# A change to a kernel

A Trainium2 kernel in raw Bass. Each change is traced through the code before it is run; then its result is given, and at the end why.

## The inputs

From the reference program:

~~~python
kernel_name = 'mk_flamingo_gated_d1_seqx_r2_73ea10'
~~~

The reference program's inputs, by name, type and shape:

~~~text
x: float32 [4, 1024, 512]
ctx_2048: float32 [4, 1024, 1024]
mask_BxS2_fk1: float32 [4, 1024]
g_xattn: float32 [1]
g_ffn: float32 [1]
L0_xattn_W_src: float32 [1024, 1024]
L0_xattn_b_src: float32 [1024]
L0_xattn_W_tgt: float32 [512, 512]
L0_xattn_b_tgt: float32 [512]
L0_xattn_W_out: float32 [512, 1024]
L0_xattn_b_out: float32 [512]
L0_ffn_w1: float32 [2048, 512]
L0_ffn_conv_w: float32 [2048, 1, 3]
L0_ffn_conv_b: float32 [2048]
L0_ffn_w2: float32 [512, 2048]
~~~

## The kernel

This version passes the check below. Parts that the changes do not touch are left out, as marked.

~~~python
from contextlib import ExitStack
import concourse.bass as bass
from concourse import mybir
F32 = mybir.dt.float32
F32R = mybir.dt.float32r
BF16 = mybir.dt.bfloat16
ALU = mybir.AluOpType
ACT = mybir.ActivationFunctionType
AX = mybir.AxisListType
P = 128
B, S, D, SRC = 4, 1024, 512, 1024
H, HD = 8, 64
HID = 2048
NT = S // P
KD, KS, KH = D // P, SRC // P, HID // P
CH = 512
NCH = B * S // CH
CT = CH // P
PAIRS = H // 2
MAGIC = 12582912.0
MASKED = -(2.0 ** 120)
LN_EPS = 1e-5
ds = bass.ds
def flamingo_gated_block(nc, x, ctxT, mask, mask_cols, g_x, g_f, wsT, bk_cols, b_v, wtT, bq_cols, woT, b_out,
                         w1T, conv_w, conv_b, w2T, ident_d, sum_d, ones_d, out):
    kd = nc.dram_tensor("k_split", (B * H, 2, HD, S), F32).ap()
    qd = nc.dram_tensor("q_split", (B * H, 2, HD, S), F32).ap()
    vd = nc.dram_tensor("v_split", (B * S, H, 2, HD), F32).ap()
    base_d = nc.dram_tensor("base", (B * S, D), F32).ap()
    x2_d = nc.dram_tensor("x2", (B * S, D), F32).ap()
    w1q_d = nc.dram_tensor("w1_ternary", (D, HID), BF16).ap()
    w2q_d = nc.dram_tensor("w2_ternary", (HID, D), BF16).ap()
    with ExitStack() as ctx:
        used = {"at": 16512}
        def sb(name, shape, dt):
            size = 2 if dt == BF16 else 4
            for n in shape[1:]:
                size *= n
            t = nc.alloc_sbuf_tensor_at(name, shape, dt, offset=used["at"])
            used["at"] += (size + 31) // 32 * 32
            return t
        def sem(name):
            return ctx.enter_context(nc.semaphore(name))
        ps = ctx.enter_context(nc.psum_tensor("ps", [P, 8, 512], F32))
        ident = sb("ident", [P, P], F32)
        identb = sb("identb", [P, P], BF16)
        sumid = sb("sumid", [P, HD], F32)
        ones = sb("ones", [P, P], F32)
        cst = sb("cst", [P, 16], F32)
        gate_x, gate_f, eps = cst[:, 0:1], cst[:, 1:2], cst[:, 2:3]
        graw = cst[:, 4:6]
        wmean, wscale = cst[:, 6:8], cst[:, 8:10]
        deq2 = cst[:, 10:11]
        deq1 = cst[:, 11:12]
        bq = sb("bq", [P, PAIRS], F32)
        bk = sb("bk", [P, PAIRS], F32)
# ... lines 57 to 62 stand in the diff
        wsh = sb("wsh", [P, KS, 2 * D], F32R)
        wsl = sb("wsl", [P, KS, 2 * D], F32R)
        WSTAGE = used["at"]
        wstage = sb("wstage", [P, 2, 1024], F32)
        wraw = sb("wraw", [P, 2, 1024], F32)
        maskb = sb("maskb", [P, CH], F32)
# ... lines 69 to 71 left out
        TOP_AB = used["at"]
# ... lines 73 to 81 left out
        stats = sb("stats", [P, CT, 6], F32)
        mv = sb("mv", [P, CT, 2], F32)
        rstd = sb("rstd", [P, 2, CT], F32)
        TOP_A = used["at"]
        CRAW = (229344 - 4 * KS * CH) // 32 * 32
        assert TOP_A <= CRAW
        used["at"] = CRAW
# ... lines 89 to 95 stand in the diff
        used["at"] = WSTAGE
        bv = sb("bv", [P, D], F32)
        vf = sb("vf", [P, D], F32)
        wtb = sb("wtb", [P, 2, 1024], BF16)
        used["at"] = PERSIST
# ... lines 101 to 135 stand in the diff
        amax = sb("amax", [P, NT], F32)
        asc = sb("asc", [P, NT], F32)
        adq = sb("adq", [P, NT], F32)
        hmax = sb("hmax", [P, KH, NT], F32)
# ... lines 140 to 145 stand in the diff
        sp_wstage = [sem(f"sp_wstage{i}") for i in range(2)]
        pool_split = sem("pool_split")
        sp_xa = [sem(f"sp_xa{i}") for i in range(2)]
        sp_maska = sem("sp_maska")
        sp_wraw = sem("sp_wraw")
        sp_q_out = [sem(f"sp_q_out{i}") for i in range(2)]
# ... lines 152 to 156 left out
        dve_a = sem("dve_a")
        act_a = sem("act_a")
        pe_at = sem("pe_at")
        pe_aq = sem("pe_aq")
        pe_ab = sem("pe_ab")
        pe_wsum = sem("pe_wsum")
# ... lines 163 to 165 left out
        sp_k_out = [sem(f"sp_k_out{i}") for i in range(2)]
        sp_v_out = [sem(f"sp_v_out{i}") for i in range(2)]
        sp_wq_out = sem("sp_wq_out")
        sp_bconst = sem("sp_bconst")
        act_ch = sem("act_ch")
        dve_cl = sem("dve_cl")
        dve_b = sem("dve_b")
        act_b = sem("act_b")
        pe_bk = sem("pe_bk")
        pe_bv = sem("pe_bv")
        sp_kq = [sem(f"sp_kq{i}") for i in range(2)]
        sp_vv = [sem(f"sp_vv{i}") for i in range(2)]
        sp_mask_c = sem("sp_mask_c")
# ... lines 179 to 186 left out
        act_th = sem("act_th")
        dve_tl = sem("dve_tl")
# ... lines 189 to 198 left out
        sp_xn_in = sem("sp_xn_in")
# ... lines 200 to 202 left out
        dve_tick = sem("dve_tick")
        dve_ln = sem("dve_ln")
        act_ln = sem("act_ln")
# ... lines 206 to 224 left out
        A_DVE_N = n
        A_ACT = {name: i + 1 for i, name in enumerate([f"th{k}" for k in range(KD)] + [f"qh{m}" for m in range(PAIRS)])}
        A_ACT_N = len(A_ACT)
        B_DVE = {}
# ... lines 229 to 234 left out
        B_DVE_N = n
# ... lines 236 to 240 left out
        LN_DVE, LN_DVE_N = counts([f"stat{i}" for i in range(NT)] + [f"aggr{i}" for i in range(NT)] + ["rstd"]
# ... lines 242 to 244 left out
        LN_ACT, LN_ACT_N = counts(["std", "row"] + [f"xT{i}" for i in range(NT // 2)])
# ... lines 246 to 270 left out
        N_FAST = 4
# ... lines 272 to 277 left out
        def _(sp):
# ... lines 279 to 303 left out
            def a_stores(b, half):
                c = b * 2 + half
                for m in range(PAIRS):
                    sl = m % 2
# ... lines 308 to 322 left out
            nxt = [N_FAST]
            for b in range(B):
                for half in range(2):
# ... lines 326 to 336 left out
                    sp.dma_start(base_d[ds(c * CH, CH), :].rearrange("(j p) d -> p j d", p=P), lna[:]).then_inc(sp_base_out, 16)
            def load_craw(b, half):
                sp.dma_start(craw[:], ctxT[ds(b, 1), :, half * CH:(half + 1) * CH].rearrange("a (k p) s -> p (a k) s", p=P)).then_inc(sp_craw, 16)
            def load_maskb(b, half):
                sp.dma_start(maskb[:], mask[ds(b, 1), half * CH:(half + 1) * CH].broadcast_to([P, CH])).then_inc(sp_maskk, 16)
# ... lines 342 to 347 stand in the diff
                    sp.wait_ge(dve_cl, c * KS + 2 * KS)
                    sp.sem_inc(sp_tick, 1)
                    load_craw(b + 1, half)
                for m in range(PAIRS):
                    sl = m % 2
                    sp.wait_ge(act_b, c * B_ACT_N + B_ACT[f"kh{m}"])
                    sp.sem_inc(sp_tick, 1)
                    sp.wait_ge(dve_b, c * B_DVE_N + B_DVE[f"kl{m}"])
                    sp.sem_inc(sp_tick, 1)
                    for w, t in ((0, kqh), (1, kql)):
                        for e in range(2):
                            sp.dma_start(kd[ds(b * H + 2 * m + e, 1), w, :, half * CH:(half + 1) * CH].rearrange("a d s -> (a d) s"),
                                         t[e * HD:(e + 1) * HD, sl, :].bitcast(F32)).then_inc(sp_k_out[sl], 16)
                if not (last and half):
                    load_maskb(b + half, 1 - half)
                for j in range(CT):
                    sp.wait_ge(dve_b, c * B_DVE_N + B_DVE[f"vl{j}"])
                    sp.sem_inc(sp_tick, 1)
                    sp.dma_start(vd[ds(c * CH + j * P, P)], vst[:, j % 2].bitcast(F32)).then_inc(sp_v_out[j % 2], 16)
                sp.wait_ge(dve_b, c * B_DVE_N + B_DVE["wb1"])
                sp.sem_inc(sp_tick, 1)
                for i, dst in enumerate((w1q_flat, w2q_flat)):
                    sp.dma_start(dst[ds(c * P, P), :], wtb[:, i, :]).then_inc(sp_wq_out, 16)
                if not (last and half):
                    load_wraw(c + 1)
# ... lines 373 to 377 left out
            sp.wait_ge(sp_base_out, 16 * NCH + 16)
            sp.wait_ge(pe_ab, NCH * CT + CT)
            sp.dma_start(maskc[:], mask_cols).then_inc(sp_bconst, 16)
            for sl in range(2):
                sp.sem_inc(sp_v_out[sl], 16)
            sp.wait_ge(dve_cl, KS)
            load_craw(0, 1)
# ... lines 385 to 404 stand in the diff
                    sp.wait_ge(pe_s, (hd - 1) * NT)
                    sp.sem_inc(sp_tick, 1)
                    load_kq(hd, slot)
# ... lines 408 to 415 stand in the diff
                sp.dma_start(bx[:], base_d[ds(b * S, S), :].rearrange("(j p) d -> p j d", p=P)).then_inc(sp_bx, 16)
                if not last:
                    sp.wait_ge(dve_mbias, b + 1)
                    sp.sem_inc(sp_tick, 1)
                    load_mask(b + 1)
                with sp.Fori(1, PAIRS) as pi:
                    load_pair(b, pi)
                if not last:
                    load_pair(b + 1, 0)
                sp.wait_ge(dve_x2, b * NT + NT + 1)
# ... lines 426 to 444 stand in the diff
                sp.dma_start(x2[:], x2_d[ds(b * S, S), :].rearrange("(j p) d -> p j d", p=P)).then_inc(sp_x2_in, 16)
            def store(b):
                sp.wait_ge(dve_d, b * D_DVE_N + D_DVE_N)
# ... lines 448 to 454 stand in the diff
                sp.sem_inc(sp_tick, 1)
                load_xn(b + 1)
                store(b)
            store_load(B - 1)
            store(B - 1)
            sp.wait_ge(sp_out, 16 * B + 16)
        @block.gpsimd
        def _(pool):
            for i in range(N_FAST, N_SPLIT):
# ... lines 464 to 467 left out
                nc.gpsimd.tensor_tensor(lo, stage(i, hi), hi.bitcast(F32), ALU.subtract).then_inc(pool_split, 1)
        T_CREDIT = 8
        PV_CREDIT = 10
# ... lines 471 to 476 stand in the diff
                               accum_out=rsum[:, i % 8:i % 8 + 1]).then_inc(act_p, 1)
            def evac(q, qi):
                act.wait_ge(pe_pv, q + PV_CREDIT + 1)
                act.wait_ge(pe_r, q + 1)
                act.activation(ot[:, qi % 2, :], ps[:, 6 + qi % 2, 0:256], ACT.Copy).then_inc(act_ot, 1)
            act.sem_inc(pe_r, 2)
            def pair(b, pi, first, last, end):
                g0, q0 = b * STEPS + pi * (2 * NT), b * (STEPS // 2) + pi * NT
                for k in range(2 * NT):
                    qi = k // 2
                    if k % 2 == 0:
                        act.wait_ge(pe_pv, q0 + qi + PV_CREDIT - 1)
                    for u in range(2):
                        act.wait_ge(pe_t, 2 * g0 + T_CREDIT + 2 * k + u + 1)
                        act.activation(pth[:, qi % 2, 4 * u:4 * u + 4, (k % 2) * P:(k % 2 + 1) * P],
                                       ps[:, 4 + u, :].rearrange("p (j t) -> p j t", j=4), ACT.Copy).then_inc(act_th, 1)
                    if not (last and k + EXP_AHEAD >= 2 * NT):
                        exp(g0 + k + EXP_AHEAD, k + EXP_AHEAD)
# ... lines 495 to 506 stand in the diff
                    pair(b, pi, False, False, False)
                pair(b, PAIRS - 1, False, True, end)
                for i in range(NT):
# ... lines 510 to 515 stand in the diff
            with act.Fori(0, B - 1) as b:
                batch(b, False)
            batch(B - 1, True)
        @block.scalar
        def _(act):
            def std(c):
                act.wait_ge(dve_af, c * AF_DVE_N + AF_DVE[f"aggr{CT - 1}"])
                act.activation(rstd[:, 0, :], mv[:, :, 1], ACT.Sqrt, bias=eps).then_inc(act_std, 1)
# ... lines 524 to 553 left out
            def split_hi(c, slot):
                act.wait_ge(sp_craw, c * 16 + 16)
                act.wait_ge(pe_bv, c * CT + 4)
                for k in range(KS):
                    act.activation(chh[:, slot, k, :], craw[:, k, :], ACT.Copy).then_inc(act_ch, 1)
            def b_chunk(b, half, last):
                c = b * 2 + half
                if not last:
                    split_hi(c + 1, 1 - half)
                for m in range(PAIRS):
                    act.wait_ge(dve_b, c * B_DVE_N + B_DVE[f"k{m}"])
                    act.wait_ge(sp_k_out[m % 2], c * 128 + 64 * (m // 2) + 64)
                    act.activation(kqh[:, m % 2, :], kq[:, m % 2, :], ACT.Copy).then_inc(act_b, 1)
                for j in range(CT):
                    act.wait_ge(dve_b, c * B_DVE_N + B_DVE[f"v{j}"])
# ... lines 569 to 577 stand in the diff
            for half in range(2):
                b_chunk(B - 1, half, half == 1)
            c_act(act)
            def ln_std(b):
                act.wait_ge(dve_ln, b * LN_DVE_N + LN_DVE[f"aggr{NT - 1}"])
                act.activation(rs2[:, 0, :], mv2[:, :, 1], ACT.Sqrt, bias=eps).then_inc(act_ln, 1)
# ... lines 584 to 590 left out
            def ffn(b, nxt):
# ... lines 592 to 598 left out
                def integers(i):
                    act.wait_ge(dve_d, dn + D_DVE[f"sc{i}"])
                    if i >= 2:
                        act.wait_ge(pe_ht, b * NT + i - 1)
                    act.activation(hi8[:, i % 2, :], hT[:, i, :], ACT.Copy, bias=-MAGIC).then_inc(act_d, 1)
# ... lines 604 to 611 left out
                for i in range(NT):
# ... lines 613 to 617 left out
                    act.activation(hq[:, i % 2].rearrange("p j t -> p (j t)"),
                                   ps[:, 4 + 2 * (i % 2):6 + 2 * (i % 2), :].rearrange("p a t -> p (a t)").bitcast(BF16), ACT.Copy).then_inc(act_d, 1)
                    if nxt and i == 1:
                        ln_std(b + 1)
                    if nxt and i == NT - 2:
                        ln_row(b + 1)
# ... lines 624 to 636 stand in the diff
                dve.wait_ge(pe_t, 2 * g + T_CREDIT - 6)
                dve.sem_inc(dve_tick, 1)
                dve.tensor_tensor_reduce(out=pr[:, i % 4, :], in0=ps[:, 2 * (i % 2):2 * (i % 2) + 2, :].rearrange("p a t -> p (a t)"),
                                         in1=mbias[:], scale=-1.0 / HD ** 0.5, scalar=3.0e38, op0=ALU.add, op1=ALU.min,
                                         accum_out=nmax[:, i % 4:i % 4 + 1]).then_inc(dve_s, 1)
            def inverse(q, qi):
                dve.wait_ge(act_p, 2 * q + 2)
                dve.wait_ge(dve_upd, q + 1)
                dve.reciprocal(rinv[:, qi % 2, :], rsum[:, 2 * (qi % 4):2 * (qi % 4) + 2]).then_inc(dve_rinv, 1)
            def update(q, hh, qi):
                dve.wait_ge(dve_rinv, q + 1)
                dve.wait_ge(pe_r, q + 2 + 1)
                dve.tensor_tensor(upd[:, 2 * (qi % 4):2 * (qi % 4) + 2, ds(hh * HD, HD)],
                                  ps[:, 6 + qi % 2, 256:256 + 2 * HD].rearrange("p (a d) -> p a d", a=2),
                                  rinv[:, qi % 2, :].unsqueeze(2).broadcast_to([P, 2, HD]), ALU.mult).then_inc(dve_upd, 1)
            def bias(b):
# ... lines 653 to 655 left out
            def pair(b, pi, first, last, end):
                g0, q0, h0 = b * STEPS + pi * (2 * NT), b * (STEPS // 2) + pi * NT, pi * 2
                for k in range(2 * NT):
# ... lines 659 to 666 left out
                    qi = k // 2 - 2
                    if not (first and k < 4):
                        if k % 2 == 0:
                            inverse(q0 + qi, qi)
                        else:
                            update(q0 + qi, h0 + (qi // 4), qi)
# ... lines 673 to 684 stand in the diff
                    pair(b, pi, False, False, False)
                pair(b, PAIRS - 1, False, True, end)
                dve.wait_ge(sp_bx, b * 16 + 16)
                for i in range(NT):
                    dve.wait_ge(act_uh, b * NT + i + 1)
                    dve.tensor_tensor(utl[:, i % 2], ps[:, 4 + i % 2, :].rearrange("p (k t) -> p k t", k=KD),
# ... lines 691 to 696 stand in the diff
                dve.scalar_tensor_tensor(out=bx[:, i, :], in0=ps[:, 6 + i % 2, :], scalar=gate_x, in1=bx[:, i, :],
                                         op0=ALU.mult, op1=ALU.add).then_inc(dve_x2, 1)
            dve.sem_inc(dve_upd, 2)
            dve.sem_inc(dve_x2, 1)
            bias(0)
# ... lines 702 to 707 left out
        def _(dve):
# ... lines 709 to 727 left out
            def a_chunk(b, slot, last):
# ... lines 729 to 738 left out
                for i in range(2):
                    dve.tensor_reduce(wabs[:, i, ds(c, 1)], wraw[:, i, :], AX.X, ALU.add,
                                      apply_absolute_value=True).then_inc(dve_a, 1)
# ... lines 742 to 760 left out
            for i in range(N_FAST):
                dve.wait_ge(act_wh, i + 1)
                dve.tensor_tensor(splits[i][2], stage(i, splits[i][1]), splits[i][1].bitcast(F32), ALU.subtract).then_inc(dve_wl, 1)
            dve.wait_ge(act_const, 1)
            dve.tensor_scalar(bo[:], bo[:], gate_x, None, ALU.mult).then_inc(dve_const, 1)
            dve.wait_ge(dve_const, 2)
            with dve.Fori(0, B - 1) as b:
                for slot in range(2):
# ... lines 769 to 784 stand in the diff
                    dve.wait_ge(act_ch, c * KS + k + 1)
                    dve.tensor_tensor(chl[:, slot, k, :], craw[:, k, :], chh[:, slot, k, :].bitcast(F32), ALU.subtract).then_inc(dve_cl, 1)
            def b_chunk(b, half, last):
                c = b * 2 + half
                dn, an = c * B_DVE_N, c * B_ACT_N
                if not last:
                    split_lo(c + 1, 1 - half)
                dve.wait_ge(sp_maskk, c * 16 + 16)
                for m in range(PAIRS):
                    dve.wait_ge(pe_bk, c * PAIRS + m + 1)
                    if m >= 2:
                        dve.wait_ge(dve_b, dn + B_DVE[f"kl{m - 2}"])
                    dve.scalar_tensor_tensor(out=kq[:, m % 2, :], in0=ps[:, m, :], scalar=bk[:, m:m + 1], in1=maskb[:],
                                             op0=ALU.add, op1=ALU.mult).then_inc(dve_b, 1)
                    dve.wait_ge(act_b, an + B_ACT[f"kh{m}"])
                    dve.wait_ge(dve_b, dn + B_DVE[f"k{m}"])
                    dve.tensor_tensor(kql[:, m % 2, :], kq[:, m % 2, :], kqh[:, m % 2, :].bitcast(F32), ALU.subtract).then_inc(dve_b, 1)
                for j in range(CT):
                    dve.wait_ge(pe_bv, c * CT + 8 + j + 1)
                    dve.tensor_tensor(vf[:], ps[:, 4 + j, :], bv[:], ALU.add).then_inc(dve_b, 1)
                    dve.wait_ge(act_b, an + B_ACT[f"vh{j}"])
                    dve.wait_ge(dve_b, dn + B_DVE[f"v{j}"])
                    dve.scalar_tensor_tensor(out=vst[:, j % 2, :, 1, :], in0=vf[:].rearrange("p (h d) -> p h d", h=H),
                                             scalar=maskc[:, ds(c * CT + j, 1)], in1=vst[:, j % 2, :, 0, :].bitcast(F32),
                                             op0=ALU.mult, op1=ALU.subtract).then_inc(dve_b, 1)
                    dve.wait_ge(dve_b, dn + B_DVE[f"vl{j}"])
                    if j % 2 == 0:
                        ternary(c, j // 2)
            def ternary(c, i):
                if i == 0:
                    dve.wait_ge(sp_wraw2, c * 32 + 32)
                    dve.wait_ge(sp_wq_out, c * 32 + 16)
                dve.tensor_scalar(wraw[:, i, :], wraw[:, i, :], wscale[:, i:i + 1], MAGIC, ALU.mult, ALU.add).then_inc(dve_b, 1)
                dve.wait_ge(dve_b, c * B_DVE_N + B_DVE[f"wr{i}"])
# ... lines 819 to 874 stand in the diff
                    dve.wait_ge(dve_d, dn + D_DVE[name])
                def scaled(j):
                    dve.wait_ge(pe_h, b * KH + j + 1)
                    if j >= 2:
                        done(f"c2{j - 2}")
                    dve.tensor_tensor(gp[:, j % 2, 1:S + 1], ps[:, 2 * (j % 2):2 * (j % 2) + 2, :].rearrange("p a t -> p (a t)"),
                                      row[:], ALU.mult).then_inc(dve_d, 1)
# ... lines 882 to 907 left out
                dve.reciprocal(hsc[:], hm[:]).then_inc(dve_d, 1)
                done("hrec")
                dve.tensor_scalar(hsc[:], hsc[:], 127.0, None, ALU.mult).then_inc(dve_d, 1)
                dve.tensor_scalar(hdq[:], hm[:], deq2, None, ALU.mult).then_inc(dve_d, 1)
                done("hdq")
# ... lines 913 to 919 stand in the diff
                    if i + 3 < NT:
                        round_up(i + 3)
                    if i + 2 < NT:
                        steps[i + 2]()
                    dve.wait_ge(pe_o, b * NT + i + 1)
                    dve.scalar_tensor_tensor(out=x2[:, i, :], in0=ps[:, i % 2, :], scalar=hdq[:, i:i + 1], in1=x2[:, i, :],
                                             op0=ALU.mult, op1=ALU.add).then_inc(dve_d, 1)
# ... lines 927 to 933 stand in the diff
            ffn(B - 1, False)
        def split_mm(pe, acc, lhs, rhs, n):
# ... lines 936 to 941 left out
        def c_pe(pe):
            def score(g, k, wait):
                sl, i = (k // NT) % 2, k % NT
                if wait:
                    pe.wait_ge(dve_s, g - 1)
                for t in range(2):
                    acc = ps[:, 2 * (k % 2) + t, :]
                    pe.matmul(acc, qqh[:, sl, i * P:(i + 1) * P], kk[:, sl, t * 512:(t + 1) * 512], start=True, stop=False)
                    last = pe.matmul(acc, qql[:, sl, i * P:(i + 1) * P], kk[:, sl, t * 512:(t + 1) * 512], start=False, stop=True)
                last.then_inc(pe_s, 1)
# ... lines 952 to 959 left out
            def product(q, qi, half):
                sl = (qi // 4) % 2
# ... lines 962 to 970 left out
            def back(q, qi):
                pe.wait_ge(act_ot, q + 1)
                for i in range(2):
                    last = pe.matmul(ps[:, 6 + qi % 2, 256 + i * HD:256 + (i + 1) * HD], ot[:, qi % 2, i * P:(i + 1) * P], sumid[:],
                                     start=True, stop=True)
                last.then_inc(pe_r, 1)
            def pair(b, pi, first, last, end):
                g0, q0 = b * STEPS + pi * (2 * NT), b * (STEPS // 2) + pi * NT
                def product_of(k):
                    if k % NT == 2:
                        sl = (k // NT) % 2
# ... lines 982 to 985 left out
                def score_of(k):
                    if k == NT:
                        pe.wait_ge(sp_kq[1], (b * PAIRS + pi) * 80 + 80)
                    if k == 2 * NT:
                        pe.wait_ge(sp_kq[0], (b * PAIRS + pi) * 80 + 160)
                    score(g0 + k, k % (2 * NT), True)
                for k in range(2 * NT):
# ... lines 993 to 995 left out
                    if not (last and k + S_AHEAD >= 2 * NT):
                        score_of(k + S_AHEAD)
                    if not (first and k < 2):
                        product_of(k)
                if last:
# ... lines 1001 to 1014 stand in the diff
                        pe.wait_ge(dve_ul, b * NT + i - 1)
                    for k in range(KD):
                        last = pe.transpose(ps[:, 4 + i % 2, k * P:(k + 1) * P], upd[:, i, k * P:(k + 1) * P], ident[:])
# ... lines 1018 to 1036 left out
            pe.sem_inc(pe_t, T_CREDIT)
            pe.sem_inc(pe_pv, PV_CREDIT)
            pe.sem_inc(dve_tl, 2)
            pe.wait_ge(pool_split, POOL_ALL)
# ... lines 1041 to 1046 stand in the diff
        @block.tensor
        def _(pe):
            def turn(c):
                pe.wait_ge(dve_af, c * AF_DVE_N + AF_DVE_N)
                for k in range(KD):
# ... lines 1052 to 1054 left out
            def a_chunk(c, first, last):
                for k in range(KD):
                    pe.wait_ge(dve_a, c * A_DVE_N + A_DVE[f"tl{k}"])
                    for m in range(PAIRS):
# ... lines 1059 to 1064 left out
                        if k == KD - 1:
                            mm.then_inc(pe_aq, 1)
                if not last:
                    turn(c + 1)
                if first:
                    pe.wait_ge(dve_wl, N_FAST)
                for j in range(CT):
                    pe.wait_ge(dve_a, c * A_DVE_N + A_DVE[f"q{j}"])
# ... lines 1073 to 1078 stand in the diff
            a_chunk(0, True, False)
            with pe.Fori(1, NCH - 1) as c:
# ... lines 1081 to 1089 stand in the diff
                for m in range(PAIRS):
                    if not first:
# ... lines 1092 to 1097 stand in the diff
                    split_mm(pe, ps[:, 4 + j, :], lambda k: (chh[:, half, k, j * P:(j + 1) * P], chl[:, half, k, j * P:(j + 1) * P]),
                             lambda k: (wsh[:, k, D:2 * D], wsl[:, k, D:2 * D]), KS).then_inc(pe_bv, 1)
            for half in range(2):
                b_chunk(0, half, half == 0)
# ... lines 1102 to 1108 stand in the diff
                for t in range(2):
                    last = pe.matmul(ps[:, 2 + t, :], ones[:], diag[:, 4 * t:4 * t + 4, :], start=True, stop=True)
                last.then_inc(pe_row, 1)
            def ln_turn(b, u):
                pe.wait_ge(dve_ln, b * LN_DVE_N + LN_DVE[f"xi{2 * u + 1}"])
# ... lines 1114 to 1122 left out
            def ffn(b, nxt):
                dn, an = b * D_DVE_N, b * D_ACT_N
                def first(j):
# ... lines 1126 to 1217 left out
~~~

## The check

Each version is built for the chip and then run in the instruction-level simulator with its race detector on. The run must end, and the outputs must be finite and agree with the reference within bounds. A version can fail by a data race, a semaphore race, a deadlock, NaN or inf, wrong values, a read of memory that it has not written, or a refusal by the build. The simulator fills memory that was never written with NaN and refuses most reads of bytes that still belong to an earlier tile. The race detector takes semaphore waits and drains, with what follows from them, as order. Queue order serves between TensorE's matmuls and transposes, except in the row-tile case below; on another engine it does not order a compute instruction's write after an earlier compute instruction's read, whatever the distance. It also counts as data races, when nothing orders them, two engines on one PSUM bank and 32-partition quadrant, reads included; two matmuls from different row tiles of one tiling mode into one bank and quadrant; and two Pool instructions in which different Q7 cores both read or both write the same 16 partitions, the cores being counted from each operand's start partition. A wait on an engine's compute instruction covers its earlier compute instructions. Most reads of SBUF or PSUM bytes last written under another tensor's name are refused, padding included.

## Change 1, to the kernel above

~~~diff
--- before.py
+++ after.py
@@ -57,6 +57,7 @@
         convw = sb("convw", [P, KH, 3], F32)
         convb = sb("convb", [P, KH], F32)
         wabs = sb("wabs", [P, 2, 8], F32)
+        WO2 = used["at"]
         wo2h = sb("wo2h", [P, KD, D], F32R)
         wo2l = sb("wo2l", [P, KD, D], F32R)
         PERSIST = used["at"]
@@ -89,7 +90,9 @@
         craw = sb("craw", [P, KS, CH], F32)
         used["at"] = TOP_AB
         chh = sb("chh", [P, 2, KS, CH], F32R)
+        CHL = used["at"]
         chl = sb("chl", [P, 2, KS, CH], F32R)
+        CHUNK_END = used["at"]
         vst = sb("vst", [P, 2, H, 2, HD], F32R)
         maskc = sb("maskc", [P, NCH * CT], F32)
         assert used["at"] <= CRAW
@@ -101,35 +104,57 @@
         w1q = sb("w1q", [P, KD, HID], BF16)
         w2q = sb("w2q", [P, KH, D], BF16)
         TOP_W = used["at"]
+        SLOT = 4 * KS * CH
+        used["at"] = TOP_AB
         kk = sb("kk", [P, 2, S], F32R)
         qqh = sb("qqh", [P, 2, S], F32R)
+        used["at"] = CHL
         qql = sb("qql", [P, 2, S], F32R)
+        VV = used["at"]
         vv = sb("vv", [P, 2, NT, 2 * HD], F32R)
+        used["at"] = TOP_AB + SLOT
+        upd = sb("upd", [P, NT, D], F32)
+        used["at"] = CHL + SLOT
+        bx = sb("bx", [P, NT, D], F32)
+        XN = used["at"]
+        used["at"] = MASK = XN + 4 * NT * D
+        assert CRAW <= MASK
         mraw = sb("mraw", [P, S], F32)
         mbias = sb("mbias", [P, S], F32)
+        D_SMALL = used["at"]
+        used["at"] = TOP_W
         pr = sb("pr", [P, 4, S], F32)
+        pth = sb("pth", [P, 2, NT, 256], F32R)
+        ptl = sb("ptl", [P, 2, NT, 256], F32R)
+        ot = sb("ot", [P, 2, 256], F32)
+        uth = sb("uth", [P, 2, KD, P], F32R)
+        utl = sb("utl", [P, 2, KD, P], F32R)
         nmax = sb("nmax", [P, 4], F32)
         rsum = sb("rsum", [P, 8], F32)
         rinv = sb("rinv", [P, 2, 2], F32)
-        pth = sb("pth", [P, 2, NT, 256], F32R)
-        ptl = sb("ptl", [P, 2, NT, 256], F32R)
-        ot = sb("ot", [P, 2, 256], F32)
-        upd = sb("upd", [P, NT, D], F32)
-        uth = sb("uth", [P, 2, KD, P], F32R)
-        utl = sb("utl", [P, 2, KD, P], F32R)
-        bx = sb("bx", [P, NT, D], F32)
+        assert used["at"] <= TOP_AB
         used["at"] = TOP_W
+        hT = sb("hT", [P, NT, HID], F32)
+        xi = sb("xi", [P, NT, D], BF16)
+        diag = sb("diag", [P, NT, P], F32)
+        assert used["at"] <= TOP_AB + SLOT
+        used["at"] = TOP_AB + SLOT
+        gp = sb("gp", [P, 2, S + 2], F32)
+        row = sb("row", [P, S], F32)
+        assert used["at"] <= CHL
+        used["at"] = CHL
+        xiT = sb("xiT", [P, KD, S], BF16)
+        used["at"] = VV
+        h = sb("h", [P, 2, S], F32)
+        used["at"] = CHL + SLOT
+        x2 = sb("x2t", [P, NT, D], F32)
+        used["at"] = XN
         xn = sb("xn", [P, NT, D], F32)
-        x2 = sb("x2t", [P, NT, D], F32)
-        xi = sb("xi", [P, NT, D], BF16)
-        xiT = sb("xiT", [P, KD, S], BF16)
-        row = sb("row", [P, S], F32)
-        diag = sb("diag", [P, NT, P], F32)
-        gp = sb("gp", [P, 2, S + 2], F32)
-        h = sb("h", [P, 2, S], F32)
-        hT = sb("hT", [P, NT, HID], F32)
+        used["at"] = WO2
         hi8 = sb("hi8", [P, 2, HID], BF16)
         hq = sb("hq", [P, 2, KH, P], BF16)
+        assert used["at"] <= PERSIST
+        used["at"] = D_SMALL
         st2 = sb("st2", [P, NT, 6], F32)
         mv2 = sb("mv2", [P, NT, 2], F32)
         rs2 = sb("rs2", [P, 2, NT], F32)
@@ -140,6 +165,7 @@
         hm = sb("hm", [P, NT], F32)
         hsc = sb("hsc", [P, NT], F32)
         hdq = sb("hdq", [P, NT], F32)
+        assert used["at"] <= 229344
         sp_const = sem("sp_const")
         act_const = sem("act_const")
         dve_const = sem("dve_const")
@@ -342,6 +368,15 @@
             def load_wraw(c):
                 for i, src in enumerate((w1_flat, w2_flat)):
                     sp.dma_start(wraw[:, i, :], src[ds(c * P, P), :]).then_inc(sp_wraw2, 16)
+            def load_kq(hd, slot):
+                sp.dma_start(kk[:, slot, :].bitcast(F32), kd[ds(hd, 1)].rearrange("a w d s -> (a w d) s")).then_inc(sp_kq[slot], 16)
+                for w, t in ((0, qqh), (1, qql)):
+                    for e in range(2):
+                        sp.dma_start(t[e * HD:(e + 1) * HD, slot, :].bitcast(F32), qd[ds(hd, 1), w].rearrange("a d s -> (a d) s")).then_inc(sp_kq[slot], 16)
+            def load_vv(b, hh, slot):
+                sp.dma_start(vv[:, slot].bitcast(F32), vd[ds(b * S, S), ds(hh, 1)].rearrange("(j p) a w d -> p j (a w d)", p=P)).then_inc(sp_vv[slot], 16)
+            def load_mask(b):
+                sp.dma_start(mraw[:], mask[ds(b, 1), :].broadcast_to([P, S])).then_inc(sp_mask_c, 16)
             def b_chunk(b, half, last):
                 c = b * 2 + half
                 if not last:
@@ -385,20 +420,24 @@
             with sp.Fori(0, B - 1) as b:
                 for half in range(2):
                     b_chunk(b, half, False)
-            for half in range(2):
-                b_chunk(B - 1, half, True)
+            b_chunk(B - 1, 0, True)
             for sl in range(2):
-                sp.wait_ge(sp_k_out[sl], 64 + 16 * 4 * 2 * NCH)
-                sp.wait_ge(sp_v_out[sl], 16 + 16 * 2 * NCH)
+                sp.wait_ge(sp_q_out[sl], 64 + 128 * NCH)
+                sp.wait_ge(sp_k_out[sl], 64 + 128 * (NCH - 1))
+                sp.wait_ge(sp_v_out[sl], 16 + 32 * (NCH - 1))
+            sp.wait_ge(pe_bv, (NCH - 1) * CT + 8)
+            sp.wait_ge(dve_cl, NCH * KS)
+            load_kq(0, 0)
+            load_mask(0)
+            load_vv(0, 0, 0)
+            load_kq(1, 1)
+            load_vv(0, 1, 1)
+            b_chunk(B - 1, 1, True)
+            for sl in range(2):
+                sp.wait_ge(sp_k_out[sl], 64 + 128 * NCH)
+                sp.wait_ge(sp_v_out[sl], 16 + 32 * NCH)
             sp.wait_ge(sp_wq_out, 16 + 32 * NCH)
             sp.wait_ge(pe_bv, NCH * CT + 8)
-            def load_kq(hd, slot):
-                sp.dma_start(kk[:, slot, :].bitcast(F32), kd[ds(hd, 1)].rearrange("a w d s -> (a w d) s")).then_inc(sp_kq[slot], 16)
-                for w, t in ((0, qqh), (1, qql)):
-                    for e in range(2):
-                        sp.dma_start(t[e * HD:(e + 1) * HD, slot, :].bitcast(F32), qd[ds(hd, 1), w].rearrange("a d s -> (a d) s")).then_inc(sp_kq[slot], 16)
-            def load_vv(b, hh, slot):
-                sp.dma_start(vv[:, slot].bitcast(F32), vd[ds(b * S, S), ds(hh, 1)].rearrange("(j p) a w d -> p j (a w d)", p=P)).then_inc(sp_vv[slot], 16)
             def load_pair(b, pi):
                 for slot in range(2):
                     hd = b * H + pi * 2 + slot
@@ -408,8 +447,8 @@
                     sp.wait_ge(pe_pv, hd * 4 + 6)
                     sp.sem_inc(sp_tick, 1)
                     load_vv(b, pi * 2 + slot, slot)
-            def load_mask(b):
-                sp.dma_start(mraw[:], mask[ds(b, 1), :].broadcast_to([P, S])).then_inc(sp_mask_c, 16)
+            def load_xn(b):
+                sp.dma_start(xn[:], x2_d[ds(b * S, S), :].rearrange("(j p) d -> p j d", p=P)).then_inc(sp_xn_in, 16)
             def sp_batch(b, last):
                 sp.wait_ge(sp_x2_out, 16 * b + 16)
                 sp.sem_inc(sp_tick, 1)
@@ -426,19 +465,13 @@
                 sp.sem_inc(sp_tick, 1)
                 sp.dma_start(x2_d[ds(b * S, S), :].rearrange("(j p) d -> p j d", p=P), bx[:]).then_inc(sp_x2_out, 16)
             sp.sem_inc(sp_x2_out, 16)
-            load_kq(0, 0)
-            load_mask(0)
-            load_vv(0, 0, 0)
-            load_kq(1, 1)
-            load_vv(0, 1, 1)
             sp.dma_start(w1q[:], w1q_d.rearrange("(k p) o -> p k o", p=P)).then_inc(sp_ffw, 16)
             sp.dma_start(w2q[:], w2q_d.rearrange("(k p) o -> p k o", p=P)).then_inc(sp_ffw, 16)
             with sp.Fori(0, B - 1) as b:
                 sp_batch(b, False)
+            load_xn(0)
             sp_batch(B - 1, True)
             sp.wait_ge(sp_x2_out, 16 * B + 16)
-            def load_xn(b):
-                sp.dma_start(xn[:], x2_d[ds(b * S, S), :].rearrange("(j p) d -> p j d", p=P)).then_inc(sp_xn_in, 16)
             def store_load(b):
                 sp.wait_ge(sp_out, 16 * b + 16)
                 sp.sem_inc(sp_tick, 1)
@@ -448,7 +481,6 @@
                 sp.sem_inc(sp_tick, 1)
                 sp.dma_start(out[ds(b * S, S), :].rearrange("(j p) d -> p j d", p=P), x2[:]).then_inc(sp_out, 16)
             sp.sem_inc(sp_out, 16)
-            load_xn(0)
             with sp.Fori(0, B - 1) as b:
                 store_load(b)
                 sp.wait_ge(dve_ln, b * LN_DVE_N + LN_DVE_N)
@@ -471,6 +503,9 @@
         STEPS = NT * H
         S_AHEAD, MAX_AHEAD, EXP_AHEAD = 4, 3, 2
         def c_act(act):
+            def ln_std(b):
+                act.wait_ge(dve_ln, b * LN_DVE_N + LN_DVE[f"aggr{NT - 1}"])
+                act.activation(rs2[:, 0, :], mv2[:, :, 1], ACT.Sqrt, bias=eps).then_inc(act_ln, 1)
             def exp(g, i):
                 act.wait_ge(dve_s, g + 1)
                 act.activation(pr[:, i % 4, :], pr[:, i % 4, :], ACT.Exp, bias=nmax[:, i % 4:i % 4 + 1], scale=-1.0,
@@ -495,12 +530,12 @@
                     if k % 2 == 0 and not (first and k < 4):
                         evac(q0 + (qi - 2), qi - 2)
                 if last:
+                    evac(q0 + NT - 2, NT - 2)
                     if not end:
                         exp(g0 + 2 * NT, 0)
-                    evac(q0 + NT - 2, NT - 2)
+                    evac(q0 + NT - 1, NT - 1)
                     if not end:
                         exp(g0 + 2 * NT + 1, 1)
-                    evac(q0 + NT - 1, NT - 1)
             def batch(b, end):
                 pair(b, 0, True, False, False)
                 with act.Fori(1, PAIRS - 1) as pi:
@@ -510,6 +545,8 @@
                     act.wait_ge(pe_ut, b * NT + i + 1)
                     act.wait_ge(pe_y, b * NT + i + 1)
                     act.activation(uth[:, i % 2], ps[:, 4 + i % 2, :].rearrange("p (k t) -> p k t", k=KD), ACT.Copy).then_inc(act_uh, 1)
+                    if end and i == 4:
+                        ln_std(0)
             act.sem_inc(pe_y, 2)
             for k in range(EXP_AHEAD):
                 exp(k, k)
@@ -569,9 +606,10 @@
                     act.wait_ge(sp_v_out[j % 2], c * 32 + 16 * (j // 2) + 16)
                     act.activation(vst[:, j % 2, :, 0, :], vf[:].rearrange("p (h d) -> p h d", h=H), ACT.Copy,
                                    scale=maskc[:, ds(c * CT + j, 1)]).then_inc(act_b, 1)
+            act.wait_ge(pe_aq, NCH * PAIRS)
+            split_hi(0, 0)
             act.wait_ge(pe_ab, NCH * CT + CT)
             act.wait_ge(sp_base_out, 16 * NCH + 16)
-            split_hi(0, 0)
             with act.Fori(0, B - 1) as b:
                 for half in range(2):
                     b_chunk(b, half, False)
@@ -624,13 +662,54 @@
                 if nxt:
                     for u in range(NT // 2):
                         ln_turned(b + 1, u)
-            ln_std(0)
             ln_row(0)
             for u in range(NT // 2):
                 ln_turned(0, u)
             with act.Fori(0, B - 1) as b:
                 ffn(b, True)
             ffn(B - 1, False)
+        def ln_steps(dve, b):
+            n0 = b * LN_DVE_N
+            def done(name):
+                dve.wait_ge(dve_ln, n0 + LN_DVE[name])
+            def stats(i0):
+                if i0 == 0:
+                    dve.wait_ge(sp_xn_in, b * 16 + 16)
+                for i in range(i0, i0 + 4):
+                    dve.bn_stats(st2[:, i, :], xn[:, i, :]).then_inc(dve_ln, 1)
+            def aggregate():
+                for i in range(NT):
+                    done(f"stat{i}")
+                    dve.sem_inc(dve_tick, 1)
+                    dve.bn_aggr(mv2[:, i, :], st2[:, i, :]).then_inc(dve_ln, 1)
+            def normal():
+                dve.wait_ge(act_ln, b * LN_ACT_N + LN_ACT["std"])
+                dve.reciprocal(rs2[:, 1, :], rs2[:, 0, :]).then_inc(dve_ln, 1)
+                done("rstd")
+                for i in range(NT):
+                    dve.tensor_scalar(xn[:, i, :], xn[:, i, :], mv2[:, i, 0:1], rs2[:, 1, i:i + 1], ALU.subtract, ALU.mult).then_inc(dve_ln, 1)
+            def maxes(i0):
+                for i in range(i0, i0 + 4):
+                    done(f"ln{i}")
+                    dve.tensor_reduce(amax[:, i:i + 1], xn[:, i, :], AX.X, ALU.max, apply_absolute_value=True).then_inc(dve_ln, 1)
+            def scales():
+                done(f"am{NT - 1}")
+                dve.tensor_scalar(amax[:], amax[:], 1e-5, None, ALU.max).then_inc(dve_ln, 1)
+                done("amc")
+                dve.reciprocal(asc[:], amax[:]).then_inc(dve_ln, 1)
+                done("rec")
+                dve.tensor_scalar(asc[:], asc[:], 127.0, None, ALU.mult).then_inc(dve_ln, 1)
+                dve.tensor_scalar(adq[:], amax[:], deq1, None, ALU.mult).then_inc(dve_ln, 1)
+                done("adq")
+                dve.tensor_tensor(diag[:], ident[:].unsqueeze(1).broadcast_to([P, NT, P]),
+                                  adq[:].unsqueeze(2).broadcast_to([P, NT, P]), ALU.mult).then_inc(dve_ln, 1)
+            def integers(i0):
+                for i in range(i0, i0 + 4):
+                    dve.tensor_scalar(xn[:, i, :], xn[:, i, :], asc[:, i:i + 1], MAGIC, ALU.mult, ALU.add).then_inc(dve_ln, 1)
+                    done(f"xr{i}")
+                    dve.tensor_scalar(xi[:, i, :], xn[:, i, :], MAGIC, None, ALU.subtract).then_inc(dve_ln, 1)
+            return [lambda: stats(0), lambda: stats(4), aggregate, normal, lambda: maxes(0),
+                    lambda: (maxes(4), scales()), lambda: integers(0), lambda: integers(4)]
         def c_dve(dve):
             def score(g, i):
                 dve.wait_ge(pe_s, g + 1)
@@ -673,12 +752,15 @@
                 if last:
                     if not end:
                         bias(b + 1)
+                    inverse(q0 + NT - 2, NT - 2)
+                    update(q0 + NT - 2, h0 + 1, NT - 2)
+                    if not end:
                         score(g0 + 2 * NT, 0)
-                    for e, qi in enumerate((NT - 2, NT - 1)):
-                        inverse(q0 + qi, qi)
-                        update(q0 + qi, h0 + 1, qi)
-                        if not end:
-                            score(g0 + 2 * NT + e + 1, e + 1)
+                        score(g0 + 2 * NT + 1, 1)
+                    inverse(q0 + NT - 1, NT - 1)
+                    update(q0 + NT - 1, h0 + 1, NT - 1)
+                    if not end:
+                        score(g0 + 2 * NT + 2, 2)
             def batch(b, end):
                 pair(b, 0, True, False, False)
                 with dve.Fori(1, PAIRS - 1) as pi:
@@ -691,6 +773,8 @@
                                       uth[:, i % 2].bitcast(F32), ALU.subtract).then_inc(dve_ul, 1)
                     if i >= 1:
                         finish(b, i - 1)
+                    if end and i in (1, 2, 3, 5, 6, 7):
+                        ln_steps(dve, 0)[(1, 2, 3, 5, 6, 7).index(i)]()
                 finish(b, NT - 1)
             def finish(b, i):
                 dve.wait_ge(pe_y, b * NT + 2 + i + 1)
@@ -769,16 +853,6 @@
                     a_chunk(b, slot, False)
             for slot in range(2):
                 a_chunk(B - 1, slot, slot == 1)
-            N = 1.0 / (D * HID)
-            dve.wait_ge(dve_a, NCH * A_DVE_N)
-            dve.tensor_reduce(wmean, wabs[:], AX.X, ALU.add).then_inc(dve_const, 1)
-            dve.wait_ge(pe_wsum, 1)
-            dve.tensor_scalar(wmean, ps[:, 0, 0:2], N, 1e-5, ALU.mult, ALU.max).then_inc(dve_const, 1)
-            dve.wait_ge(dve_const, 4)
-            dve.reciprocal(wscale, wmean).then_inc(dve_const, 1)
-            dve.tensor_scalar(deq1, wmean[:, 0:1], 1.0 / 127.0, None, ALU.mult).then_inc(dve_const, 1)
-            dve.tensor_scalar(deq2, wmean[:, 1:2], gate_f, 1.0 / 127.0, ALU.mult, ALU.mult).then_inc(dve_const, 1)
-            dve.wait_ge(dve_const, 7)
             dve.sem_inc(sp_wq_out, 16)
             def split_lo(c, slot):
                 for k in range(KS):
@@ -819,56 +893,24 @@
                 dve.tensor_scalar(wraw[:, i, :], wraw[:, i, :], MAGIC + 1.0, MAGIC - 1.0, ALU.min, ALU.max).then_inc(dve_b, 1)
                 dve.wait_ge(dve_b, c * B_DVE_N + B_DVE[f"wc{i}"])
                 dve.tensor_scalar(wtb[:, i, :], wraw[:, i, :], MAGIC, None, ALU.subtract).then_inc(dve_b, 1)
+            dve.wait_ge(dve_a, NCH * A_DVE_N)
+            split_lo(0, 0)
+            N = 1.0 / (D * HID)
+            dve.tensor_reduce(wmean, wabs[:], AX.X, ALU.add).then_inc(dve_const, 1)
+            dve.wait_ge(pe_wsum, 1)
+            dve.tensor_scalar(wmean, ps[:, 7, 0:2], N, 1e-5, ALU.mult, ALU.max).then_inc(dve_const, 1)
+            dve.wait_ge(dve_const, 4)
+            dve.reciprocal(wscale, wmean).then_inc(dve_const, 1)
+            dve.tensor_scalar(deq1, wmean[:, 0:1], 1.0 / 127.0, None, ALU.mult).then_inc(dve_const, 1)
+            dve.tensor_scalar(deq2, wmean[:, 1:2], gate_f, 1.0 / 127.0, ALU.mult, ALU.mult).then_inc(dve_const, 1)
+            dve.wait_ge(dve_const, 7)
             dve.wait_ge(sp_bconst, 32)
-            split_lo(0, 0)
             with dve.Fori(0, B - 1) as b:
                 for half in range(2):
                     b_chunk(b, half, False)
             for half in range(2):
                 b_chunk(B - 1, half, half == 1)
             c_dve(dve)
-            def ln_steps(b):
-                n0 = b * LN_DVE_N
-                def done(name):
-                    dve.wait_ge(dve_ln, n0 + LN_DVE[name])
-                def stats(i0):
-                    if i0 == 0:
-                        dve.wait_ge(sp_xn_in, b * 16 + 16)
-                    for i in range(i0, i0 + 4):
-                        dve.bn_stats(st2[:, i, :], xn[:, i, :]).then_inc(dve_ln, 1)
-                def aggregate():
-                    for i in range(NT):
-                        done(f"stat{i}")
-                        dve.sem_inc(dve_tick, 1)
-                        dve.bn_aggr(mv2[:, i, :], st2[:, i, :]).then_inc(dve_ln, 1)
-                def normal():
-                    dve.wait_ge(act_ln, b * LN_ACT_N + LN_ACT["std"])
-                    dve.reciprocal(rs2[:, 1, :], rs2[:, 0, :]).then_inc(dve_ln, 1)
-                    done("rstd")
-                    for i in range(NT):
-                        dve.tensor_scalar(xn[:, i, :], xn[:, i, :], mv2[:, i, 0:1], rs2[:, 1, i:i + 1], ALU.subtract, ALU.mult).then_inc(dve_ln, 1)
-                def maxes(i0):
-                    for i in range(i0, i0 + 4):
-                        done(f"ln{i}")
-                        dve.tensor_reduce(amax[:, i:i + 1], xn[:, i, :], AX.X, ALU.max, apply_absolute_value=True).then_inc(dve_ln, 1)
-                def scales():
-                    done(f"am{NT - 1}")
-                    dve.tensor_scalar(amax[:], amax[:], 1e-5, None, ALU.max).then_inc(dve_ln, 1)
-                    done("amc")
-                    dve.reciprocal(asc[:], amax[:]).then_inc(dve_ln, 1)
-                    done("rec")
-                    dve.tensor_scalar(asc[:], asc[:], 127.0, None, ALU.mult).then_inc(dve_ln, 1)
-                    dve.tensor_scalar(adq[:], amax[:], deq1, None, ALU.mult).then_inc(dve_ln, 1)
-                    done("adq")
-                    dve.tensor_tensor(diag[:], ident[:].unsqueeze(1).broadcast_to([P, NT, P]),
-                                      adq[:].unsqueeze(2).broadcast_to([P, NT, P]), ALU.mult).then_inc(dve_ln, 1)
-                def integers(i0):
-                    for i in range(i0, i0 + 4):
-                        dve.tensor_scalar(xn[:, i, :], xn[:, i, :], asc[:, i:i + 1], MAGIC, ALU.mult, ALU.add).then_inc(dve_ln, 1)
-                        done(f"xr{i}")
-                        dve.tensor_scalar(xi[:, i, :], xn[:, i, :], MAGIC, None, ALU.subtract).then_inc(dve_ln, 1)
-                return [lambda: stats(0), lambda: stats(4), aggregate, normal, lambda: maxes(0),
-                        lambda: (maxes(4), scales()), lambda: integers(0), lambda: integers(4)]
             def ffn(b, nxt):
                 dn, an = b * D_DVE_N, b * D_ACT_N
                 def done(name):
@@ -913,7 +955,7 @@
                 for i in range(3):
                     round_up(i)
                 dve.wait_ge(sp_x2_in, b * 16 + 16)
-                steps = ln_steps(b + 1) if nxt else [lambda: None] * NT
+                steps = ln_steps(dve, b + 1) if nxt else [lambda: None] * NT
                 for i in range(2):
                     steps[i]()
                 for i in range(NT):
@@ -927,7 +969,7 @@
             for s in range(2):
                 dve.memset(gp[:, s, 0:1], 0.0)
                 dve.memset(gp[:, s, S + 1:S + 2], 0.0)
-            for step in ln_steps(0):
+            for step in ln_steps(dve, 0)[6:]:
                 step()
             with dve.Fori(0, B - 1) as b:
                 ffn(b, True)
@@ -1001,14 +1043,14 @@
                     product(q0 + NT - 1, NT - 1, 0)
                     if not end:
                         score_of(2 * NT)
+                    back(q0 + NT - 2, NT - 2)
                     product(q0 + NT - 1, NT - 1, 1)
-                    back(q0 + NT - 2, NT - 2)
                     if not end:
                         score_of(2 * NT + 1)
+                        score_of(2 * NT + 2)
                     back(q0 + NT - 1, NT - 1)
                     if not end:
-                        for k in range(2, S_AHEAD):
-                            score_of(2 * NT + k)
+                        score_of(2 * NT + 3)
             def project(b):
                 def turn_u(i):
                     if i >= 2:
@@ -1041,6 +1083,7 @@
             pe.wait_ge(sp_kq[0], 80)
             for k in range(S_AHEAD):
                 score(k, k, k >= 2)
+            pe.wait_ge(dve_b, NCH * B_DVE_N)
             with pe.Fori(0, B - 1) as b:
                 batch(b, False)
             batch(B - 1, True)
@@ -1073,6 +1116,7 @@
                     split_mm(pe, ps[:, 4 + j, :], lambda k: (lth[:, k, j * P:(j + 1) * P], ltl[:, k, j * P:(j + 1) * P]),
                              lambda k: (wo1h[:, k, :], wo1l[:, k, :]), KD).then_inc(pe_ab, 1)
             pe.sem_inc(pe_ab, CT)
+            pe.sem_inc(pe_bv, 8)
             pe.wait_ge(sp_const, 160)
             turn(0)
             pe.wait_ge(dve_wl, 2)
@@ -1081,9 +1125,8 @@
                 a_chunk(c, False, False)
             a_chunk(NCH - 1, False, True)
             pe.wait_ge(dve_const, 3)
-            pe.matmul(ps[:, 0, 0:2], ones[:], wmean, start=True, stop=True).then_inc(pe_wsum, 1)
+            pe.matmul(ps[:, 7, 0:2], ones[:], wmean, start=True, stop=True).then_inc(pe_wsum, 1)
             pe.wait_ge(pool_split, POOL_B)
-            pe.sem_inc(pe_bv, 8)
             def b_chunk(b, half, first):
                 c = b * 2 + half
                 pe.wait_ge(dve_cl, c * KS + KS)
@@ -1092,6 +1135,8 @@
                         pe.wait_ge(dve_b, (c - 1) * B_DVE_N + B_DVE[f"k{m}"])
                     split_mm(pe, ps[:, m, :], lambda k: (wsh[:, k, m * P:(m + 1) * P], wsl[:, k, m * P:(m + 1) * P]),
                              lambda k: (chh[:, half, k, :], chl[:, half, k, :]), KS).then_inc(pe_bk, 1)
+                if first:
+                    pe.wait_ge(dve_const, 4)
                 for j in range(CT):
                     if not first:
                         pe.wait_ge(dve_b, (c - 1) * B_DVE_N + B_DVE[f"v{j}"])
@@ -1102,7 +1147,7 @@
             with pe.Fori(1, B) as b:
                 for half in range(2):
                     b_chunk(b, half, False)
-            pe.wait_ge(dve_b, NCH * B_DVE_N)
+            pe.wait_ge(dve_b, (NCH - 1) * B_DVE_N + B_DVE[f"k{PAIRS - 1}"])
             c_pe(pe)
             def ln_row(b):
                 pe.wait_ge(dve_ln, b * LN_DVE_N + LN_DVE["diag"])
~~~

### Trace

1. Hunks in order.
- Layout: adds `WO2`, `CHL`, `CHUNK_END`. `kk`/`qqh` move to `TOP_AB`, `qql`/`vv` to `CHL`, `upd`/`bx` to the second slots, `xn` to `XN`, the masks behind it. `pr`, `pth`, `ptl`, `ot`, `uth`, `utl`, `nmax`, `rsum`, `rinv` start at `TOP_W`. `hT`, `xi`, `diag`, `gp`, `row`, `xiT`, `h`, `x2`, `hi8`, `hq` are overlaid.
- SP: `load_kq`, `load_vv`, `load_mask` run before `b_chunk(B - 1, 1, True)`, behind new waits. The final waits on `sp_k_out`, `sp_v_out`, `sp_wq_out` now follow those loads. `load_xn(0)` moves before the last batch.
- ACT: `ln_std(0)` moves into the last batch, `evac`/`exp` are reordered, and `split_hi(0, 0)` comes earlier, behind `pe_aq`.
- DVE: `ln_steps` is lifted out and six of its steps run in the last batch; `score`/`update` are reordered; `split_lo(0, 0)` comes before the weight means; the sum is read from bank 7.
- PE: `back`/`score_of` are reordered, `pe_bv` gets its 8 earlier, wsum uses bank 7, the entry to `c_pe` waits only for `k3`, and the full `dve_b` wait stands after the first four scores.

2. Early loads and the slots under them. `kk` and `qqh` are 8192 B each, so they fill `TOP_AB`..+16384, which is `chh` slot 0 (SLOT = 4*8*512 = 16384). `qql` and `vv` fill `chl` slot 0. Could chunk 6 still be reading them? `sp.wait_ge(pe_bv, (NCH - 1) * CT + 8)` is 36, which is 8 plus 7 chunks of 4, so chunk 6 is finished; chunk 7 uses slot 1. `dve_cl` at 64 covers all reads of `craw`, ACT's included because DVE waits on `act_ch` first, so `mraw` may land there. This closes.

3. DRAM sources of the early loads. `kd` of batch 0 comes from chunks 0 and 1. `sp_k_out[sl]` at 64 + 128*7 = 960 is everything issued up to then, so each of those stores has landed. `sp_v_out` at 16 + 32*7 = 240 is likewise full. `sp_q_out` is waited to 64 + 128*8; its opening increment is in left-out lines. No circular wait appears: chunk 6 on PE needs DVE's chunk 5 and splits, and SP has already issued chunk 7's mask and weight loads.

4. What did the old position of the loads also order? Formerly SP waited for the last `sp_k_out`, `sp_v_out` and `sp_wq_out`, and only then ran `load_kq(0, 0)`. PE's `pe.wait_ge(sp_kq[0], 80)` therefore carried the end of all chunk 7 stores to PE, and through `pe_s` to DVE and ACT. Now `sp_kq[0]` reaches 80 before chunk 7's stores are even issued. Which phase C buffers lie on the sources of those stores?

5. Addresses. `PERSIST` is followed by `wsh` and `wsl`, 32768 B each, so `WSTAGE` = `PERSIST` + 65536. `w1q` and `w2q` are 16384 B each, so `TOP_W` = `PERSIST` + 32768. `pr` is 16384 B and `pth` 16384 B, so `ptl` begins at `PERSIST` + 65536 = `WSTAGE`. There lie `bv` (2048), `vf` (2048), `wtb` (4096), then `wraw` (8192). `ptl` slot 0 is 8192 B and covers `wtb` exactly with its upper half. After `ptl` come `ot` on `maskb` (2048), then `uth`, `utl`, `nmax`, `rsum`, `rinv` in the bytes of lines 69 to 71. Those lines are left out; `kq`, `kqh`, `kql` are declared in no printed line and 3 * 4096 B would fit there.

6. Is the store of `wtb` for chunk 7 ordered before the write of `ptl` slot 0? SP issues `sp.dma_start(dst[ds(c * P, P), :], wtb[:, i, :]).then_inc(sp_wq_out, 16)` after `wb1`. Its completion takes `sp_wq_out` to 16 + 32*8 = 272. The waits on `sp_wq_out` are DVE's `c * 32 + 16`, which for c=7 is 240 (chunks 0 to 6), and SP's own final 272. DVE runs no later ternary. The Trainium skill's DMA page says completion is known only by the full semaphore count, so the issue order proves nothing here.

7. Could a later wait carry the 272 to DVE in time? Work released after SP's final waits is `w1q`/`w2q`, the `bx` load, the next mask and `load_pair(b, 1)`. PE first meets one of these in `if k == 2 * NT` with `sp_kq[0]` at 160, reached at loop trip k=12 of the first pair (12 + 4 = 16). `sp_kq[1]` at 80 and the first `vv` and mask loads were all early ones. `ptl` slot 0 follows the transposes and `act_th` of trips k=0 and 1. The write instruction is in left-out lines 659 to 666, but DVE must make the low half there, since ACT makes `pth` and DVE raises `dve_tl`.

8. Does the new `pe.wait_ge(dve_b, NCH * B_DVE_N)` help? It covers DVE's writes of `wtb` and `vf`, not the DMA's read. Trip k=0 thus runs once DVE is finished, while the store may still be reading. DVE's entry to `c_dve` prints only `sem_inc` calls and `bias(0)` before left-out lines 702 to 707, whose size suits the score loop and the batches. No printed line there waits for a store.

9. The same gap for `k_split`. In chunk 7 the last ACT wait for slot 0 is 7*128 + 64 + 64 = 1024, so the `m = 2` store itself, which takes it to 1088, is awaited only by SP. If `kql` or `kqh` sits in lines 69 to 71, DVE's very first `score(0, 0)`, writing `nmax` at `TOP_W` + 59392, hits such bytes at once. Either placement leaves the `wtb` collision standing.

10. PSUM at the seam. Scores 0 to 3 write banks 0 to 3 after `k3` of chunk 7, whose DVE reads of banks 0 to 3 are then over. Transposes into banks 4 and 5 wait for all of `dve_b`, which follows the reads of `v`. Bank 7 for wsum is read by DVE as `dve_const` 4, and PE waits for that before bank 7's `v3`. This one is in order.

11. The early `split_hi(0, 0)` writes `chh` slot 0 while PE may still run the last output projections. Whether `lth`/`ltl` lie there depends on left-out lines 73 to 81, so it stays open. `split_lo(0, 0)` follows every `dve_a` increment.

12. The LN moves. DVE runs the aggregate at i=3, ACT's `ln_std(0)` comes at i=4 and DVE's `normal` at i=5, so no cycle forms. `load_xn(0)` follows sp_batch(2), whose first wait is `sp_x2_out` 48, so batch 0's rows are stored. `diag` at `TOP_W` + 73728 lies past `rinv`; it may touch `qqh`, whose last scores precede the projection.

13. Weighing. The waits that remained behind the moved loads were the only link between chunk 7's store DMAs and phase C's writes over their sources. No semaphore orders DVE's `ptl` write with the DMA's read of `wtb`, on any schedule, so a detector counting order by waits should report it. In time the store would probably end first, so values would not show it. The forecast is a data race at the start of phase C, with step 11 as a lesser possibility of the same kind.

Verdict before the run: it fails with a data race (chance of passing: 12 in 100).

### Result

The version failed with a data race.

~~~text
RaceCondition: Single-core race (core 0)
WRITE(ptl_101) without proper synchronization with prior op READ(wtb_88) that updates sp_wq_out to 256, but this WRITE only waited on sp_wq_out >= 240. The prior op is SDMA packets on HWDGE queue of SP (qSPDynamicHW) engines 0,1,2,3,4,5,6,7,8,9,10,11,12,13,14,15 (#413 on engine 0).
Prior Instruction I-964 :  SP DMACopy out=[dt.bfloat16@w1_ternary_set+917504:[[1024, 128], [1, 1024]]] in=[dt.bfloat16@wtb_88_set:[[2048, 128], [1, 1024]]] queue=qSPDynamicHW mode=Copy oob_is_err=True cce_op=AluOpType.bypass single_packet=False ant_dge_precooked=True  update:S[sp_wq_out]+=16
Current Instruction I-4597 : DVE TensorTensor wait:S[act_th]>=R[DVE_tmp_4594] out=[dt.float32r@ptl_101_set+1024:[[4096, 128], [256, 4], [1, 128]]] in=[dt.float32@ps_set+2560:[[4096, 128], [1, 512]], dt.float32@pth_100_set+1024:[[4096, 128], [256, 4], [1, 128]]] op=AluOpType.subtract  update:S[dve_tl]++1
~~~

## Trying a fix

Step 6 found it: the DVE write of `ptl` holds only `sp_wq_out >= 240`, while chunk 7's first `wtb` store raises it to 256. A repair must give DVE 272, both stores complete; before `c_dve(dve)` that covers every phase C write by DVE.

~~~diff
--- before.py
+++ after.py
@@ -911,4 +911,5 @@
             for half in range(2):
                 b_chunk(B - 1, half, half == 1)
+            dve.wait_ge(sp_wq_out, 16 + 32 * NCH)
             c_dve(dve)
             def ffn(b, nxt):
~~~

The full count, 16 + 32 * 8 = 272, means that both `wtb` stores have ended, so `ptl` follows their reads. SP issues them after `wb1` without needing phase C, so no cycle forms. The stores also follow chunk 7's k and v stores on one queue, which likely covers their sources. The early layer norm and overlays were not reached by the failed run; a second fault there remains the main risk. Chance of passing: 80 in 100.

The patched version passed the check.

The pass confirms that the wait for 272, made by DVE itself, closes the race on the check; the patched version was not run on a chip. It cures the fault and keeps the early loads. It gives up overlap of the last `wtb` stores with `bias(0)` and DVE's first scores. Beside PE's `pe.wait_ge(dve_b, NCH * B_DVE_N)` the same wait would leave those free; that place was not run. That the k and v stores are covered was not tested alone.

## Why change 1 failed

The deciding rule, from the Trainium skill's DMA page, is that only the full semaphore count shows that a DMA's data has landed; DVE's finished writes of the source say nothing of the DMA's read. Before the change, SP's full waits stood ahead of `load_kq(0, 0)`, and `pe.wait_ge(sp_kq[0], 80)` carried them into phase C. On a chip a late store could put `ptl` bytes into `w1_ternary`; how likely that is was not measured.

The trace in hindsight. Steps 5 to 7 decided it, and the run bears them out: the overlap, the partial count and the lack of a later wait in time. Step 7's inference from left-out lines, that DVE writes the low half, holds. Step 4 says more than the code shows: `sp_kq[0]` can reach 80 before chunk 7's stores are issued, but SP does not wait for it.

Step 9 goes wrong. Its condition is too wide: `nmax` starts 8192 B into the bytes of lines 69 to 71, so of three 4096 B buffers there only the third would be hit by that write. It also overlooks an order. ACT waits in chunk 7 for `sp_v_out[0]` at 7 * 32 + 32 = 256, the end of a v store that SP issues after all k stores. Within a ring a later packet's write follows an earlier packet's read, and rows of 64 and 128 partitions spread over the same 16 engines. The k sources have thus been read by then, and DVE learns of it through `act_b`.

Step 11's doubt about `chh` and the projections also falls away under this check: the patched version adds no wait there and passes. Step 13 calls SP's waits the only link for all of chunk 7's stores; that holds for the `wtb` stores, but the k stores have the link through `sp_v_out[0]` as well. Its remark on timing was a guess.

To carry over. When a load is hoisted above completion waits, list which engines learned of those DMAs only through that load's semaphore, and check whether any of them overwrites a buffer that such a DMA reads, or touches bytes that it writes, with no other order between the two.
